# A change to a kernel

A Trainium2 kernel in raw Bass. Each change is traced through the code before it is run; then its result is given, and at the end why.

## The inputs

The reference program's inputs, by name, type and shape:

~~~text
x: float32 [1, 2048, 256]
ctx_1024: float32 [1, 1601, 256]
g_xattn: float32 [1]
g_ffn: float32 [1]
L0_xattn_Wq: float32 [256, 32]
L0_xattn_bq: float32 [32]
L0_xattn_Wk: float32 [256, 32]
L0_xattn_bk: float32 [32]
L0_xattn_Wv: float32 [256, 32]
L0_xattn_bv: float32 [32]
L0_xattn_Wo: float32 [32, 256]
L0_xattn_bo: float32 [256]
L0_ffn_router_w: float32 [256, 8]
L0_ffn_router_b: float32 [8]
L0_ffn_w1: float32 [8, 256, 1024]
L0_ffn_b1: float32 [8, 1024]
L0_ffn_w2: float32 [8, 1024, 256]
L0_ffn_b2: float32 [8, 256]
~~~

## The kernel

This version passes the check below. Parts that the changes do not touch are left out, as marked.

~~~python
from contextlib import ExitStack
import numpy as np
import concourse.bass as bass
from concourse import mybir
F32 = mybir.dt.float32
F32R = mybir.dt.float32r
BF16 = mybir.dt.bfloat16
F16 = mybir.dt.float16
I32 = mybir.dt.int32
U32 = mybir.dt.uint32
ALU = mybir.AluOpType
ACT = mybir.ActivationFunctionType
AX = mybir.AxisListType
P = 128
S = 2048
D = 256
KEYS = 1601
NH = 8
HD = 4
# ... lines 20 to 22 left out
EPS = 1e-5
SCALE = 1.0 / np.sqrt(np.float32(D / NH))
QT = S // P
NC = 4
CT = QT // NC
CW = CT * P
NKT = -(-KEYS // P)
FULLKT = KEYS // P
KREST = KEYS - FULLKT * P
HG = 4
NG = NH // HG
KB = [(0, 512), (512, 512), (1024, 512), (1536, KREST)]
NKB = len(KB) * NG
MAXW = 401
MAXSTEP = 400
QUARTERS = 4
UQ = 2
UW = UQ * P
PARTS = CT // UQ
PER_CHUNK = NG * PARTS
UNITS = NC * PER_CHUNK
TILES = UQ * 2 * QUARTERS
# ... lines 45 to 47 left out
KROW_M = 24
# ... lines 49 to 54 left out
KD = D // P
# ... lines 56 to 62 left out
C_ID, C_LOW, C_GRP = 0, 128, 256
C_MASK = 384
C_HEAD = 389
# ... lines 66 to 92 left out
def build(nc, x, ctxt, g_x, g_f, Wq, bq, Wk, bk, Wv, bv, Wo, bo, rw, rb, w1, b1, w2, b2, cf, cdigits, out, x2d):
# ... lines 94 to 101 left out
    with es:
        def sb(name, shape, dt=F32):
            return es.enter_context(nc.sbuf_tensor(name, shape, dt))
        def sem(name):
            return es.enter_context(nc.semaphore(name))
        cst = sb("cst", [P, C_END])
        digits = sb("digits", [P, STEPS, WAYS], I32)
        ident = cst[:, C_ID:C_ID + P]
        ident_bf = sb("ident_bf", [P, P], BF16)
# ... lines 111 to 115 left out
        tg = sb("tg", [P, 2])
# ... lines 117 to 126 left out
        def ar(name, shape, dt=F32):
            return arena.enter_context(nc.sbuf_tensor(name, shape, dt))
        kpad = ar("kpad", [P, NG, 2, KEYS], BF16)
        vp = ar("vp", [P, NKT, NG, HG, 32])
        qrows = ar("qrows", [P, NG, S], BF16)
        xs = ar("xs", [P, QT, D])
        qfull = ar("qfull", [P, NG, CW], BF16)
        xn = ar("xn", [P, CT, D])
        xnT = ar("xnT", [P, KD, CW])
        xf = ar("xf", [P, 2, CW])
        c1 = ar("c1", [P, CW], BF16)
        t1 = ar("t1", [P, CW])
        c2 = ar("c2", [P, CW], BF16)
        krows = ar("krows", [P, 2, CW], BF16)
        osb = ar("osb", [P, NG, CW])
# ... lines 142 to 149 stand in the diff
        bias_sb = ar("bias_sb", [1, 3 * 32])
        wqr = ar("wqr", [P, KD, NG, P])
        wkr = ar("wkr", [P, KD, NG, P])
        bqkr = ar("bqkr", [1, 2 * NG, P])
        biasqk = ar("biasqk", [P, 2 * NG])
        biasneg = ar("biasneg", [P, 2 * NG])
        wo_sb = ar("wo_sb", [NH * HD, D])
# ... lines 157 to 165 stand in the diff
        mhalfp = ar("mhalfp", [P, CT])
        b1_sb = ar("b1_sb", [E * NF, P])
        with nc.sbuf_tensor("ctx_sb", [P, NKT, D], F32) as ctx_sb, nc.sbuf_tensor("ctxT", [P, KD, KEYS], F32) as ctxT:
            pass
        probs = ar("probs", [P, PROBS, HG, UW])
        x2 = ar("x2", [P, CT, D])
        x2T = ar("x2T", [P, KD, CW])
        onT = ar("onT", [NH * HD, CW])
# ... lines 174 to 216 left out
        ps = es.enter_context(nc.psum_tensor("ps", [P, 8, 512], F32))
        PV, JOB = 7, 2
        CTX_BANKS = (0, 1, 3, 6)
        job = ps[:, JOB, :]
        s_cst, s_wts, s_gate, s_rwts, s_b1, s_b2 = [sem(n) for n in ("consts_in", "weights_in", "gates_in", "router_in", "b1_in", "b2_in")]
        s_x = [sem(f"x_in{c}") for c in range(NC)]
        s_ctx = [sem(f"ctx_in{c}") for c in range(4)]
        s_zero, s_wrep, s_tg, s_bob, s_bf = [sem(n) for n in ("zeroed", "weights_spread", "tanh_done", "bo_scaled", "consts_cast")]
        s_biasp, s_bias = sem("bias_psum"), sem("bias_ready")
        s_ct, s_ctt, s_ctt1 = sem("ctx_transposed"), sem("ctx_taken_low_half"), sem("ctx_taken_high_half")
        s_kp = sem("k_projected")
        s_v, s_vp = sem("v_transposed"), sem("v_ready")
        s_st1, s_mv1, s_ve1, s_rs1, s_xn = [sem(n) for n in ("ln1_stats", "ln1_mean_var", "ln1_var_eps", "ln1_rstd", "ln1_out")]
        s_st2, s_mv2, s_ve2, s_rs2, s_x2 = [sem(n) for n in ("ln2_stats", "ln2_mean_var", "ln2_var_eps", "ln2_rstd", "ln2_out")]
        s_xb = sem("x_plus_bo")
# ... lines 232 to 241 stand in the diff
        s_dve = sem("vector_chain")
        s_rd, s_re, s_sct, s_cnt, s_tot, s_dthr, s_thrb, s_gteq, s_rank, s_pos = [sem(n) for n in (
            "router_shifted", "router_exp", "score_transposed", "tile_counts", "expert_counts", "threshold_diag",
            "threshold_spread", "above_and_equal", "ranks", "positions")]
        s_score, s_dat = sem("router_scores"), sem("score_parts")
        s_oh, s_sl, s_slt, s_idx, s_idxt = [sem(n) for n in ("onehots", "slots", "slots_taken", "indices", "indices_taken")]
        s_ip, s_im, s_ig = sem("put_indices"), sem("middle_indices"), sem("get_indices")
        s_gat, s_tr, s_th, s_tl = sem("rows_gathered"), sem("rows_transposed"), sem("rows_high"), sem("rows_low")
        s_w1in = [sem(f"w1_in_half{h}") for h in range(2)]
        s_w2in = [sem(f"w2_in_half{h}") for h in range(2)]
        s_w1h, s_w1l, s_w2h, s_w2l = [sem(n) for n in ("w1_high", "w1_low", "w2_high", "w2_low")]
        s_hit = sem("slot_tiles_hit")
        s_W1, s_hf, s_hh, s_hl = sem("up_done"), sem("h_ready"), sem("h_high"), sem("h_low")
        s_dn, s_bi, s_eo, s_put = sem("down_steps"), sem("b2_added"), sem("expert_out"), sem("rows_added")
# ... lines 256 to 258 left out
        def at_least(eng, s, n):
            if isinstance(n, int) and n <= 0:
                return
            eng.wait_ge(s, n)
        def apart(eng, s, n):
            at_least(eng, s, n)
            if not isinstance(n, int):
                eng.nop(nofuse=True)
        def unit(u):
            c, r = divmod(u, PER_CHUNK)
            return c, r // PARTS, r % PARTS, r
        def tiles_by(u, i):
            return min(TILES * UNITS, TILES * (u + 1) + TILES * (i + 1 + 2 * LEAD) // (2 * NKT))
        def act_bank(n):
            return n % 3
        def dve_bank(n):
            return 3 + 2 * (n % 2)
        def band(p):
# ... lines 277 to 285 stand in the diff
            return BLOCKS.index(("q", 0, g)) + 1 if c == 0 else NKB + NG * c + g + 1
        def split_rest(eng, op, n, half, w):
            apart(eng, s_rows, n)
            apart(eng, s_c1, n + 1)
            apart(eng, s_xf, n + 1)
            op.tensor_tensor(t1[:, 0:w], xf[:, half, 0:w], c1[:, 0:w], ALU.add).then_inc(s_t1, 1)
        def split_rows(eng, op, n, w, dst):
            apart(eng, s_c2, n + 1)
            op.tensor_tensor(dst, t1[:, 0:w], c2[:, 0:w], ALU.add).then_inc(s_rows, 1)
        @block.sync
        def _(sp):
            sp.sem_inc(s_x2st, 16)
# ... lines 298 to 302 left out
            for j in range(3):
                sp.dma_start(ctx_sb[:, 4 * j:4 * j + 4, :], ctx_v[:, 4 * j:4 * j + 4, :]).then_inc(s_ctx[j], 16)
                if j == 0:
                    sp.dma_start(xs[:, 0:CT, :], x_v[:, 0:CT, :]).then_inc(s_x[0], 16)
            sp.dma_start(ctx_sb[0:KREST, FULLKT, :], ctxt[0, FULLKT * P:KEYS, :]).then_inc(s_ctx[3], 16)
            for c in range(1, NC):
                sp.dma_start(xs[:, CT * c:CT * c + CT, :], x_v[:, CT * c:CT * c + CT, :]).then_inc(s_x[c], 16)
# ... lines 310 to 312 left out
            sp.dma_start(wo_sb[:, :], Wo).then_inc(s_rwts, 16)
# ... lines 314 to 318 left out
            def load_w1(e, half):
                a = FF // 2 * half
                sp.dma_start(w1raw[:, :, a:a + FF // 2], w1_v[:, e, :, a:a + FF // 2]).then_inc(s_w1in[half], 16)
            def load_w2(e, half):
                a = NF // 2 * half
                sp.dma_start(w2raw[:, a:a + NF // 2, :], w2_v[:, e, a:a + NF // 2, :]).then_inc(s_w2in[half], 16)
# ... lines 325 to 327 left out
            with sp.Fori(0, NC) as c:
                sp.wait_ge(s_x1, c + 1)
                sp.dma_start(out_v[:, bass.ts(c, CT), :], xs[:, bass.ts(c, CT), :]).then_inc(s_out1, 16)
                sp.wait_ge(s_x2, c + 1)
                sp.dma_start(x2_v[:, bass.ts(c, CT), :], x2[:, :, :]).then_inc(s_x2st, 16)
            for e in range(1, E):
# ... lines 334 to 338 left out
                for half in range(2):
# ... lines 340 to 342 left out
                    load_w2(e, half)
            sp.wait_ge(s_out1, 16 * NC)
            sp.wait_ge(s_x2st, 16 * (NC + 1))
            sp.wait_ge(s_put, 16 * NT * E)
        @block.gpsimd
        def _(pool):
            nc.gpsimd.memset(mhalfp[:, :], -0.5)
# ... lines 350 to 369 stand in the diff
                at_least(pool, s_kpad1, b - 1)
# ... lines 371 to 383 stand in the diff
                at_least(pool, s_X, KD * c)
                pool.wait_ge(s_x2st, 16 * (c + 1))
                pool.wait_ge(s_rs2, c + 1)
                for t in range(CT):
                    last = nc.gpsimd.tensor_scalar(x2[:, t, :], xs[:, CT * c + t, :], mv2[:, t, 0:1], rstd2[:, t:t + 1],
                                                   ALU.subtract, ALU.mult)
                last.then_inc(s_x2, 1)
            def first_weights():
                for pair in range(PAIRS):
# ... lines 393 to 398 left out
                    nc.gpsimd.tensor_tensor(w1l[:, :, a:a + 2 * P], w1raw[:, :, a:a + 2 * P],
                                            w1h[:, :, a:a + 2 * P].bitcast(F32), ALU.subtract).then_inc(s_w1l, 1)
                    pool.wait_ge(s_w2h, pair + 1)
                    nc.gpsimd.tensor_tensor(w2l[:, f:f + 2, :], w2raw[:, f:f + 2, :],
                                            w2h[:, f:f + 2, :].bitcast(F32), ALU.subtract).then_inc(s_w2l, 1)
# ... lines 404 to 420 stand in the diff
                apart(pool, s_tr, KD * e)
                apart(pool, s_ig, e + 1)
                for t in range(NT):
                    nc.gpsimd.indirect_dma_start(
                        out=toks[:, t, :], out_offset=None, in_=x2d,
                        in_offset=bass.IndirectOffsetOnAxis(ap=idx_get[:, t:t + 1], axis=0)).then_inc(s_gat, 16)
            def keep_put(e):
                at_least(pool, s_put, 16 * NT * e)
# ... lines 429 to 435 left out
            def scatter(e):
                for t in range(NT):
                    apart(pool, s_eo, NT * e + t + 1)
                    nc.gpsimd.indirect_dma_start(
                        out=out_rows, out_offset=bass.IndirectOffsetOnAxis(ap=idx_put[:, t:t + 1], axis=0),
                        in_=eo[:, t, :], in_offset=None, compute_op=ALU.add).then_inc(s_put, 16)
# ... lines 442 to 444 left out
            nc.gpsimd.tensor_tensor(res[:, :, :], score[:, :, :], dat[:, :, :, 2], ALU.subtract).then_inc(s_dat, 1)
# ... lines 446 to 448 left out
            nc.gpsimd.tensor_tensor(dat[:, :, :, 4], res[:, :, :], dat[:, :, :, 3], ALU.subtract).then_inc(s_dat, 1)
            pool.wait_ge(s_x2st, 16 * (NC + 1))
# ... lines 451 to 453 left out
            pool.wait_ge(s_out1, 16 * NC)
# ... lines 455 to 462 left out
        def _(act):
            def take(dst, src, s):
                return nc.scalar.activation(dst, src, ACT.Copy).then_inc(s, 1)
            def qk_bias(n, half, kind, g, w, bank, s_ready, cnt_ready):
# ... lines 467 to 473 left out
                nc.scalar.activation(c1[:, 0:w], ps[:, bank, 0:w], ACT.Identity, bias=biasneg[:, col:col + 1],
                                     scale=cst[:, mask:mask + 1]).then_inc(s_c1, 1)
                nc.scalar.activation(xf[:, half, 0:w], ps[:, bank, 0:w], ACT.Identity, bias=bias).then_inc(s_xf, 1)
# ... lines 477 to 485 left out
            def split_middle(n, kind, w):
# ... lines 487 to 489 left out
                nc.scalar.activation(c2[:, 0:w], t1[:, 0:w], ACT.Copy, scale=cst[:, mask:mask + 1]).then_inc(s_c2, 1)
            act.wait_ge(s_cst, 16)
            nc.scalar.activation(ident_bf[:, :], ident, ACT.Copy).then_inc(s_bf, 1)
            for j in range(4):
# ... lines 494 to 500 left out
                if j == 2:
                    for k in range(KD):
                        act.wait_ge(s_T, k + 1)
# ... lines 504 to 511 left out
            nc.scalar.activation(tg[:, :], gates[:, :], ACT.Tanh).then_inc(s_tg, 1)
            def pad_k1(j):
                lo, w = KB[j]
                act.wait_ge(s_rows, 5 + j + 1)
                for b in range(2):
                    last = nc.scalar.activation(kpad[:, 1, b, lo:lo + w], krows[:, j % 2, 0:w], ACT.Copy,
                                                scale=cst[:, C_HEAD + b:C_HEAD + b + 1])
                last.then_inc(s_kpad1, 1)
            taken = [0]
            def next_bank():
                taken[0] += 1
                return act_bank(taken[0] - 1)
# ... lines 524 to 533 left out
            def exp(u, kt, p):
                w = kt_rows(kt)
                step = NKT * u + kt
                act.wait_ge(s_sc, 2 * step + p + 1)
                if p == 0:
                    at_least(act, s_pv, step + 1 - PROBS)
                out_p = probs[0:w, step % PROBS, 2 * p:2 * p + 2, :].rearrange("p h q -> p (h q)")
                nc.scalar.activation(out_p, ps[0:w, next_bank(), :], ACT.Exp, scale=float(SCALE)).then_inc(s_ex, 1)
            def take_o(u):
                c, g, h, r = unit(u)
# ... lines 544 to 549 stand in the diff
            def take_X(c, k, bank):
                act.wait_ge(s_X, KD * c + k + 1)
                take(x2T[:, k, :], ps[:, bank, :], s_Xt)
# ... lines 553 to 567 stand in the diff
                        k = Q_AT.index((r, kt))
                        n = NKB + NG * (c + 1) + k
                        qk_bias(n, k, "q", k, CW, next_bank(), s_Q, NG * (c + 1) + k + 1)
                    if c + 1 < NC and (r, kt - 2) in Q_AT:
                        split_middle(NKB + NG * (c + 1) + Q_AT.index((r, kt - 2)), "q", CW)
                    if c > 0 and (r, kt) in X2_AT:
                        take_X(c - 1, X2_AT.index((r, kt)), next_bank())
            take_o(UNITS - 1)
# ... lines 576 to 590 left out
            for e in range(E):
# ... lines 592 to 603 left out
                for t in range(NT):
# ... lines 605 to 607 left out
                    nc.scalar.activation(eo[:, t, :], biased[:, t, :], ACT.Copy, scale=gall[:, e, t:t + 1]).then_inc(s_eo, 1)
        @block.vector
        def _(dve):
# ... lines 611 to 630 left out
            for j in range(2):
                for g in range(NG):
                    last = nc.vector.tensor_copy(
                        bqkr[:, NG * j + g, :].rearrange("p (h j d) -> p h j d", h=HG, d=HD)[:, :, 0:6, :],
                        bias_sb[:, 32 * j + 16 * g:32 * j + 16 * g + 16].rearrange("p (h d) -> p h d", d=HD).unsqueeze(2).to_broadcast([1, HG, 6, HD]))
            last.then_inc(s_wrep, 1)
            dve.wait_ge(s_biasp, 1)
            nc.vector.tensor_copy(biasqk[:, 0:NG], job[:, 0:NG])
            nc.vector.tensor_scalar(biasneg[:, 0:NG], job[:, 0:NG], cst[:, C_MASK:C_MASK + 1], None, ALU.mult)
# ... lines 640 to 698 stand in the diff
                lo, w = KB[j]
                split(j, j % 2, w, 2, krows[:, j % 2, 0:w])
                dve.wait_ge(s_rows, j + 1)
                for b in range(2):
# ... lines 703 to 708 stand in the diff
                taken[0] += 1
                return dve_bank(taken[0] - 1)
            def max_tile(n):
                u, j = divmod(n, TILES)
# ... lines 713 to 736 stand in the diff
                dve.wait_ge(s_S, n + 1)
                nc.vector.reciprocal(rec[:, :, :], sums[:, :, :, HD]).then_inc(s_rec, 1)
                if g == 0:
                    at_least(dve, s_N, c)
                dve.wait_ge(s_rec, n + 1)
# ... lines 742 to 748 stand in the diff
                                               ALU.mult, ALU.add).then_inc(s_x1, 1)
            def w1_low(e, pair):
                a = 2 * P * pair
                dve.wait_ge(s_w1h, PAIRS * e + pair + 1)
                nc.vector.tensor_tensor(w1l[:, :, a:a + 2 * P], w1raw[:, :, a:a + 2 * P],
                                        w1h[:, :, a:a + 2 * P].bitcast(F32), ALU.subtract).then_inc(s_w1l, 1)
            def w2_split(e, pair):
# ... lines 756 to 760 left out
                nc.vector.tensor_tensor(w2l[:, f:f + 2, :], w2raw[:, f:f + 2, :],
                                        w2h[:, f:f + 2, :].bitcast(F32), ALU.subtract).then_inc(s_w2l, 1)
            def take_L(c, bank):
                dve.wait_ge(s_R, c + 1)
                nc.vector.tensor_tensor(lg[:, CT * c:CT * c + CT, :], ps[:, bank, 0:CT * E].rearrange("p (t e) -> p t e", e=E),
                                        rbb[:, :].unsqueeze(1).to_broadcast([P, CT, E]), ALU.add).then_inc(s_lg, 1)
            dve.wait_ge(s_zero, 2)
            for n in range(TILES):
                max_tile(n)
# ... lines 770 to 779 stand in the diff
                c, g, h, r = unit(u)
                for kt in range(NKT):
                    for p in range(2):
# ... lines 783 to 810 stand in the diff
            nc.vector.tensor_copy(grp_bf[:, :], cst[:, C_GRP:C_GRP + P])
            nc.vector.tensor_copy(ones_bf[:, :], cst[:, C_ONE:C_ONE + P])
# ... lines 813 to 821 stand in the diff
            dve.wait_ge(s_lg, NC)
            dve.wait_ge(s_out1, 16 * NC)
            dve.wait_ge(s_x2st, 16 * (NC + 1))
            link(nc.vector.tensor_reduce(rmax[:, :], lg[:, :, :], AX.X, ALU.max))
            nc.vector.tensor_tensor(rex[:, :, :], lg[:, :, :], rmax[:, :].unsqueeze(2).to_broadcast([P, QT, E]),
                                    ALU.subtract).then_inc(s_rd, 1)
# ... lines 828 to 835 left out
            nc.vector.tensor_tensor(score[:, :, :], rex[:, :, :].rearrange("p t e -> p e t"),
                                    rsum[:, :].unsqueeze(1).to_broadcast([P, E, QT]), ALU.mult).then_inc(s_score, 1)
# ... lines 838 to 840 left out
            def search_step(b):
                nc.vector.tensor_tensor(cand[:, :].unsqueeze(1), thr[:, :].unsqueeze(1).to_broadcast([P, 1, WAYS]),
                                        digits[:, bass.ds(b, 1), :], ALU.bitwise_or).then_inc(s_dve, 1)
# ... lines 844 to 849 left out
                nc.vector.scalar_tensor_tensor(met[:, :], ps[:, 1, 0:WAYS], float(TOPK), cand[:, :].bitcast(F32),
                                               ALU.is_ge, ALU.mult).then_inc(s_dve, 1)
                dve.wait_ge(s_dve, base + 3 * b + 2)
                nc.vector.tensor_reduce(thr[:, :].bitcast(F32), met[:, :], AX.X, ALU.max).then_inc(s_dve, 1)
# ... lines 854 to 858 left out
            nc.vector.tensor_scalar(dthr[:, :], ident, thr[:, :].bitcast(F32), None, ALU.mult).then_inc(s_dthr, 1)
# ... lines 860 to 879 left out
            nc.vector.scalar_tensor_tensor(pos[:, :], posa[:, :], BIG, posb[:, :], ALU.add, ALU.add).then_inc(s_pos, 1)
# ... lines 881 to 891 left out
            def hits(e):
# ... lines 893 to 896 left out
                nc.vector.tensor_tensor(dat_hit[:, :, :, :], dat[:, e, :, :].unsqueeze(2).to_broadcast([P, QT, NT, 5]),
                                        hit[:, :, :].unsqueeze(3).to_broadcast([P, QT, NT, 5]), ALU.mult).then_inc(s_oh, 1)
            ch = chain[0]
            def slots(e):
# ... lines 901 to 904 left out
                nc.vector.scalar_tensor_tensor(idx_new[:, :], slot[:, :, 0], float(QT), slot[:, :, 1], ALU.mult, ALU.add).then_inc(s_idx, 1)
                nc.vector.tensor_tensor(gsum[:, :], slot[:, :, 2], slot[:, :, 3], ALU.add).then_inc(s_dve, 1)
                dve.wait_ge(s_dve, ch + 2 * e + 1)
                nc.vector.tensor_tensor(gsum[:, :], gsum[:, :], slot[:, :, 4], ALU.add).then_inc(s_dve, 1)
                dve.wait_ge(s_dve, ch + 2 * e + 2)
                nc.vector.tensor_scalar(gall[:, bass.ds(e, 1), :], gsum[:, :].unsqueeze(1), tg[:, 1:2], None, ALU.mult)
            def rows_low(e):
                for k in range(KD):
                    dve.wait_ge(s_th, KD * e + k + 1)
                    nc.vector.tensor_tensor(tokl[:, k, :], ps[:, 1 + k, :], tokh[:, k, :].bitcast(F32), ALU.subtract).then_inc(s_tl, 1)
# ... lines 915 to 921 left out
            for e in range(E):
                for f in range(NF):
                    n = NF * e + f
                    dve.wait_ge(s_hf, n + 1)
                    nc.vector.tensor_tensor(h1l[:, f, :], hf[:, f % 2, :], h1h[:, f, :].bitcast(F32), ALU.subtract).then_inc(s_hl, 1)
# ... lines 927 to 940 left out
                for t in range(NT):
# ... lines 942 to 944 left out
                    nc.vector.tensor_tensor(biased[:, t, :], ps[:, 5 + t // 2, a:a + D], b2b[:, e, :], ALU.add).then_inc(s_bi, 1)
        @block.tensor
        def _(pe):
            mm = nc.tensor.matmul
# ... lines 949 to 968 left out
            def transpose_xn(c, k, bank):
                pe.wait_ge(s_xn, c + 1)
                for t in range(CT):
                    last = nc.tensor.transpose(ps[:, bank, P * t:P * t + P], xn[:, t, P * k:P * k + P], ident)
                last.then_inc(s_T, 1)
# ... lines 974 to 1005 left out
            def next_act(reader):
                n = len(act_readers)
                if n >= 3:
                    pe.wait_ge(*act_readers[n - 3])
                act_readers.append(reader)
                return act_bank(n)
            def next_dve(reader):
                n = len(dve_readers)
                if n >= 2:
                    pe.wait_ge(*dve_readers[n - 2])
                dve_readers.append(reader)
                return dve_bank(n)
            def max_tile(n):
                u, j = divmod(n, TILES)
                c, g, h, r = unit(u)
                t, a, kq = j // (2 * QUARTERS), j // QUARTERS % 2, j % QUARTERS
                if j == 0 and h == 0:
                    pe.wait_ge(s_rows, rows_of(c, g))
                if n < 4:
                    pe.wait_ge(s_kpad0, n + 1)
                    pe.wait_ge(s_xf, 4)
                if (c, g, h, j) == (0, 1, 0, 0):
                    pe.wait_ge(s_kpad1, 4)
                bank = next_dve((s_mr, n + 1))
                lo, q = MAXSTEP * kq, CW * c + UW * h + P * t
                for b in range(2):
# ... lines 1032 to 1041 stand in the diff
                w = kt_rows(kt)
                bank = next_act((s_ex, 2 * (NKT * u + kt) + p + 1))
                for b in range(2):
                    last = mm(ps[0:w, bank, UW * b:UW * b + UW], kpad[band(p), g, b, P * kt:P * kt + w],
                              qfull[band(p), g, UW * h:UW * h + UW], start=True, stop=True)
                last.then_inc(s_sc, 1)
            def pv(u, kt):
                c, g, h, r = unit(u)
# ... lines 1050 to 1058 left out
            def transpose_o(c, g, bank):
                pe.wait_ge(s_o, PER_CHUNK * c + PARTS * (g + 1))
                for t in range(CT):
                    last = nc.tensor.transpose(ps[:, bank, P * t:P * t + P], osb[:, g, P * t:P * t + P], ident)
                last.then_inc(s_S, 1)
            def transpose_back(c, bank):
                pe.wait_ge(s_on, NG * (c + 1))
                for t in range(CT):
# ... lines 1067 to 1076 stand in the diff
                for t in range(CT):
                    last = nc.tensor.transpose(ps[:, bank, P * t:P * t + P], x2[:, t, P * k:P * k + P], ident)
                last.then_inc(s_X, 1)
            def router(c, bank):
                pe.wait_ge(s_Xt, KD * (c + 1))
# ... lines 1082 to 1106 left out
            for u in range(UNITS):
                c, g, h, r = unit(u)
                pe.wait_ge(s_qf, u + 1)
                if (c, r) == (0, PARTS):
                    pe.wait_ge(s_vp, len(KB) * NG)
                for kt in range(NKT):
# ... lines 1113 to 1120 left out
                    elif u > 0:
                        pv(u - 1, NKT - 2 + kt)
                    if kt == PLACE and u + 1 < UNITS:
                        place_max(u + 1)
                    if (r, kt) == O_THIS:
                        transpose_o(c, 0, next_dve((s_on, NG * c + 1)))
                    if c > 0 and (r, kt) == O_LAST:
# ... lines 1128 to 1135 stand in the diff
                    if c + 1 < NC and (r, kt) in Q_AT:
                        k = Q_AT.index((r, kt))
                        q_project(c + 1, k, next_act((s_xf, NKB + NG * (c + 1) + k + 1)))
                    if c > 0 and (r, kt) in X2_AT:
                        k = X2_AT.index((r, kt))
                        transpose_x2(c - 1, k, next_act((s_Xt, KD * (c - 1) + k + 1)))
                    if c > 0 and (r, kt) == ROUTER_AT:
                        router(c - 1, next_dve((s_lg, c)))
            c = NC - 1
            for k in range(NKT - 2, NKT):
                pv(UNITS - 1, k)
            pe.wait_ge(s_ex, 2 * NKT * UNITS)
            for sem_n in dve_readers[-2:]:
                pe.wait_ge(*sem_n)
            transpose_o(c, 1, 3)
# ... lines 1151 to 1157 stand in the diff
            pe.wait_ge(s_score, 1)
            nc.tensor.transpose(ps[:, 0, 0:P], score[:, :, :].rearrange("p e t -> p (e t)"), ident).then_inc(s_sct, 1)
            with pe.Fori(0, TURNS) as turn:
                for j in range(STEPS // TURNS):
                    pe.wait_ge(s_cnt, STEPS // TURNS * turn + j + 1)
                    mm(ps[:, 1, 0:WAYS], grp_bf[:, :], cnt[:, :], start=True, stop=True).then_inc(s_tot, 1)
            pe.wait_ge(s_dthr, 1)
            mm(ps[:, 2, 0:P], cst[:, C_ONE:C_ONE + P], dthr[:, :], start=True, stop=True).then_inc(s_thrb, 1)
            pe.wait_ge(s_gteq, 1)
            mm(ps[:, 3, 0:256], low_bf[:, :], gteq[:, :, :].rearrange("p j n -> p (j n)"), start=True, stop=True)
            mm(ps[:, 4, 0:P], ones_bf[:, :], gteq[:, 0, :], start=True, stop=True).then_inc(s_rank, 1)
# ... lines 1169 to 1199 left out
            def down(e, f, t):
                out_t = ps[:, 5 + t // 2, D * (t % 2):D * (t % 2) + D]
# ... lines 1202 to 1244 left out
~~~

## The check

Each version is built for the chip and then run in the instruction-level simulator with its race detector on. The run must end, and the outputs must be finite and agree with the reference within bounds. A version can fail by a data race, a semaphore race, a deadlock, NaN or inf, wrong values, a read of memory that it has not written, or a refusal by the build. The simulator fills memory that was never written with NaN and refuses most reads of bytes that still belong to an earlier tile.

## Change 1, to the kernel above

~~~diff
--- before.py
+++ after.py
@@ -142,8 +142,8 @@
         rec = ar("rec", [P, CT, HG])
         on = ar("on", [P, CT, NG, HG, HD])
         mparts = ar("mparts", [P, UQ, HG, 32], BF16)
-        mquart = ar("mquart", [P, UQ, 2, 2, QUARTERS])
-        nmax = ar("nmax", [P, UQ, HG])
+        mquart = ar("mquart", [P, 2, UQ, 2, 2, QUARTERS])
+        mneg = ar("mneg", [P, UQ, HG, 32])
         wq_sb = ar("wq_sb", [P, KD, 32])
         wk_sb = ar("wk_sb", [P, KD, 32])
         wv_sb = ar("wv_sb", [P, KD, 32])
@@ -157,9 +157,9 @@
         bob = ar("bob", [P, D])
         rw_sb = ar("rw_sb", [P, KD, E])
         rbb = ar("rbb", [P, E])
-        stats1 = ar("stats1", [P, CT, 6])
-        mv1 = ar("mv1", [P, CT, 2])
-        rstd1 = ar("rstd1", [P, CT])
+        stats1 = ar("stats1", [P, QT, 6])
+        mv1 = ar("mv1", [P, QT, 2])
+        rstd1 = ar("rstd1", [P, QT])
         stats2 = ar("stats2", [P, CT, 6])
         mv2 = ar("mv2", [P, CT, 2])
         rstd2 = ar("rstd2", [P, CT])
@@ -232,10 +232,11 @@
         s_T, s_Tt, s_Q = sem("xn_transposed"), sem("xn_taken"), sem("q_projected")
         s_xf, s_c1, s_t1, s_c2, s_rows, s_kpad0, s_kpad1 = [sem(n) for n in (
             "qk_biased", "qk_high", "qk_rest", "qk_middle", "qk_rows", "k_padded_group0", "k_padded_group1")]
-        s_mm, s_mr, s_nm, s_mhi, s_mp, s_mpl, s_qf = [sem(n) for n in ("max_scores", "max_reduced", "max_negated", "max_high", "max_parts", "max_placed", "q_full")]
+        s_mm, s_mr, s_mp, s_mpl, s_qf = [sem(n) for n in ("max_scores", "max_reduced", "max_parts", "max_placed", "q_full")]
         s_sc, s_ex, s_pv, s_o = sem("scores"), sem("probs_ready"), sem("pv_done"), sem("o_taken")
         s_S, s_rec, s_on = sem("o_transposed"), sem("rowsum_inverse"), sem("o_normalised")
         s_N, s_Nt = sem("o_back"), sem("o_back_taken")
+        s_wt = sem("wo_scaled")
         s_W, s_x1, s_X, s_Xt, s_R, s_lg = [sem(n) for n in ("wo_done", "x1_ready", "x2_transposed", "x2T_taken", "router_done", "logits")]
         s_out1, s_x2st = sem("x1_stored"), sem("x2_stored")
         s_b1p, s_b1t = sem("b1_transposed"), sem("b1_ready")
@@ -277,9 +278,10 @@
             return slice(64 * p, 64 * p + 64)
         EARLY = tiles_by(0, -1) - TILES
         PLACE = 10
-        O_THIS, O_LAST, BACK_AT, WO_AT = (2, 4), (0, 4), (0, 7), (0, 10)
+        O_THIS, O_LAST, BACK_AT, WO_AT = (2, 4), (0, 4), (0, 7), ((0, 10), (0, 12))
         XN_AT, Q_AT = ((0, 9), (0, 11)), ((1, 3), (1, 6))
         X2_AT, ROUTER_AT = ((2, 6), (2, 8)), (2, 11)
+        LN1_AT, LN2_AT = ((0, 0), (0, 1), (0, 2), (0, 3)), ((1, 2), (1, 3), (1, 4), (1, 5))
         FIRST_VALUES, FIRST_KEYS, FIRST_QUERIES = (2, 6, 10, 13), (3, 7), 11
         BLOCKS = [("k", j, 0) for j in range(4)] + [("q", 0, 0)] + [("k", j, 1) for j in range(4)] + [("q", 0, 1)]
         def rows_of(c, g):
@@ -350,20 +352,30 @@
             nc.gpsimd.memset(wqr[:, :, :, :], 0.0)
             nc.gpsimd.memset(wkr[:, :, :, :], 0.0)
             nc.gpsimd.memset(bqkr[:, :, :], 0.0).then_inc(s_zero, 1)
+            nc.gpsimd.memset(mneg[:, :, :, :], 0.0)
             nc.gpsimd.memset(mparts[:, :, :, :], 0.0).then_inc(s_zero, 1)
             nc.gpsimd.memset(vp[:, :, :, :, :], 0.0).then_inc(s_zero, 1)
             pool.wait_ge(s_zero, 3)
             nc.gpsimd.memset(vp[:, :, :, :, HD:HD + 1].rearrange("p k g h d -> p (k g h) d"), 1.0).then_inc(s_zero, 1)
             def rstd(c, mv, rs, s_mv, s_ve, s_rs):
-                apart(pool, s_mv, c + 1)
-                nc.gpsimd.tensor_scalar(rs[:, :], mv[:, :, 1], EPS, None, ALU.add).then_inc(s_ve, 1)
-                apart(pool, s_ve, c + 1)
-                nc.gpsimd.tensor_tensor(rs[:, :], rs[:, :], mhalfp[:, :], ALU.pow).then_inc(s_rs, 1)
+                pool.wait_ge(s_mv, c + 1)
+                nc.gpsimd.tensor_scalar(rs, mv, EPS, None, ALU.add).then_inc(s_ve, 1)
+                pool.wait_ge(s_ve, c + 1)
+                nc.gpsimd.tensor_tensor(rs, rs, mhalfp[:, :], ALU.pow).then_inc(s_rs, 1)
+            def rstd_1(c):
+                rstd(c, mv1[:, CT * c:CT * c + CT, 1], rstd1[:, CT * c:CT * c + CT], s_mv1, s_ve1, s_rs1)
+            def rstd_2(c):
+                rstd(c, mv2[:, :, 1], rstd2[:, :], s_mv2, s_ve2, s_rs2)
             def add_bo(c):
                 apart(pool, s_xn, c + 1)
                 nc.gpsimd.tensor_tensor(xs[:, bass.ts(c, CT), :], xs[:, bass.ts(c, CT), :],
                                         bob[:, :].unsqueeze(1).to_broadcast([P, CT, D]), ALU.add).then_inc(s_xb, 1)
-            rstd(0, mv1, rstd1, s_mv1, s_ve1, s_rs1)
+            def add_wo(c):
+                pool.wait_ge(s_xb, c + 1)
+                pool.wait_ge(s_wt, 2 * (c + 1))
+                rows = xs[:, CT * c:CT * c + CT, :]
+                nc.gpsimd.tensor_tensor(rows, rows, x2[:, :, :], ALU.add).then_inc(s_x1, 1)
+            rstd_1(0)
             for b, (lo, w) in enumerate(KB):
                 split_rest(pool, nc.gpsimd, 5 + b, (5 + b) % 2, w)
                 pool.wait_ge(s_kpad0, 4)
@@ -371,13 +383,16 @@
                 split_rows(pool, nc.gpsimd, 5 + b, w, krows[:, b % 2, 0:w])
             split_rest(pool, nc.gpsimd, 9, 1, CW)
             split_rows(pool, nc.gpsimd, 9, CW, qrows[:, 1, 0:CW])
+            rstd_1(1)
+            rstd_1(2)
             pool.wait_ge(s_bob, 1)
             add_bo(0)
             def ln1_apply(c):
                 at_least(pool, s_T, KD * c)
                 pool.wait_ge(s_rs1, c + 1)
                 for t in range(CT):
-                    last = nc.gpsimd.tensor_scalar(xn[:, t, :], xs[:, CT * c + t, :], mv1[:, t, 0:1], rstd1[:, t:t + 1],
+                    n = CT * c + t
+                    last = nc.gpsimd.tensor_scalar(xn[:, t, :], xs[:, n, :], mv1[:, n, 0:1], rstd1[:, n:n + 1],
                                                    ALU.subtract, ALU.mult)
                 last.then_inc(s_xn, 1)
             def ln2_apply(c):
@@ -404,17 +419,21 @@
             for c in range(NC):
                 n = NKB + NG * (c + 1)
                 if c + 1 < NC:
-                    rstd(c + 1, mv1, rstd1, s_mv1, s_ve1, s_rs1)
+                    if c + 1 == NC - 1:
+                        rstd_1(c + 1)
                     ln1_apply(c + 1)
                     add_bo(c + 1)
+                if c > 0:
+                    add_wo(c - 1)
+                if c + 1 < NC:
                     for g in range(NG):
                         split_rest(pool, nc.gpsimd, n + g, g, CW)
                         split_rows(pool, nc.gpsimd, n + g, CW, qrows[:, g, CW * (c + 1):CW * (c + 2)])
                 if c > 0:
-                    rstd(c - 1, mv2, rstd2, s_mv2, s_ve2, s_rs2)
+                    rstd_2(c - 1)
                     ln2_apply(c - 1)
             first_weights()
-            rstd(NC - 1, mv2, rstd2, s_mv2, s_ve2, s_rs2)
+            rstd_2(NC - 1)
             def gather(e):
                 apart(pool, s_idx, e + 1)
                 nc.gpsimd.tensor_copy(idx_get[:, :], idx_new[:, :]).then_inc(s_ig, 1)
@@ -544,6 +563,17 @@
                 act.wait_ge(s_pv, NKT * (u + 1))
                 at_least(act, s_S, NG * (c - 1) + g + 1)
                 take(osb[:, g, UW * h:UW * h + UW], ps[:, PV, 0:UW], s_o)
+            def q_full(u):
+                c, g, h, r = unit(u)
+                act.wait_ge(s_mpl, u + 1)
+                at_least(act, s_sc, 2 * NKT * (u + 1 - PER_CHUNK))
+                take(qfull[:, g, UW * h:UW * h + UW], ps[:, PV, UW:2 * UW], s_qf)
+            def scale_wo(c, half, bank):
+                act.wait_ge(s_W, 2 * c + half + 1)
+                act.wait_ge(s_x2st, 16 * (c + 1))
+                at_least(act, s_X, KD * c)
+                nc.scalar.activation(x2[:, 2 * half:2 * half + 2, :], ps[:, bank, :].rearrange("p (t d) -> p t d", d=D), ACT.Copy,
+                                     scale=tg[:, 0:1]).then_inc(s_wt, 1)
             def take_N(c, bank):
                 act.wait_ge(s_N, c + 1)
                 take(onT[:, :], ps[0:NH * HD, bank, :], s_Nt)
@@ -553,15 +583,20 @@
             def take_xn(c, k, bank):
                 act.wait_ge(s_T, KD * c + k + 1)
                 take(xnT[:, k, :], ps[:, bank, :], s_Tt)
+            q_full(0)
             for u in range(UNITS):
                 c, g, h, r = unit(u)
                 for kt in range(NKT):
                     exp(u, kt, 0)
+                    if kt == PLACE + 1 and u + 1 < UNITS:
+                        q_full(u + 1)
                     exp(u, kt, 1)
                     if kt == 1 and u > 0:
                         take_o(u - 1)
                     if c > 0 and (r, kt) == BACK_AT:
                         take_N(c - 1, next_bank())
+                    if c > 0 and (r, kt) in WO_AT:
+                        scale_wo(c - 1, WO_AT.index((r, kt)), next_bank())
                     if c + 1 < NC and (r, kt) in XN_AT:
                         take_xn(c + 1, XN_AT.index((r, kt)), next_bank())
                     if c + 1 < NC and (r, kt) in Q_AT:
@@ -640,59 +675,55 @@
             nc.vector.tensor_scalar(biasneg[:, NG:2 * NG], job[:, NG:2 * NG], cst[:, C_MASK + 2:C_MASK + 3], None, ALU.mult)
             nc.vector.tensor_scalar(biasqk[:, NG:2 * NG], job[:, NG:2 * NG], cst[:, C_MASK + 4:C_MASK + 5], None,
                                     ALU.add).then_inc(s_bias, 1)
-            def ln_stats(c, src, st, s_st, ts=range(CT)):
-                for t in ts:
-                    last = nc.vector.bn_stats(st[:, t, :], src(t))
+            def ln1_stats(c, t):
+                if t == 0:
+                    dve.wait_ge(s_x[c], 16)
+                last = nc.vector.bn_stats(stats1[:, CT * c + t, :], xs[:, CT * c + t, :])
                 if t == CT - 1:
-                    last.then_inc(s_st, 1)
-            def ln_aggr(c, st, mv, s_st, s_mv):
-                apart(dve, s_st, c + 1)
+                    last.then_inc(s_st1, 1)
+            def ln1_aggr(c):
+                dve.wait_ge(s_st1, c + 1)
+                for t in range(CT * c, CT * c + CT):
+                    last = nc.vector.bn_aggr(mv1[:, t, :], stats1[:, t, :])
+                last.then_inc(s_mv1, 1)
+            def ln1_apply_first():
+                dve.wait_ge(s_rs1, 1)
                 for t in range(CT):
-                    last = nc.vector.bn_aggr(mv[:, t, :], st[:, t, :])
-                last.then_inc(s_mv, 1)
-            def ln_apply(c, src, dst, mv, rs, s_rs, s_done, ts):
-                if 0 in ts:
-                    dve.wait_ge(s_rs, c + 1)
-                for t in ts:
-                    last = nc.vector.tensor_scalar(dst[:, t, :], src(t), mv[:, t, 0:1], rs[:, t:t + 1], ALU.subtract, ALU.mult)
+                    last = nc.vector.tensor_scalar(xn[:, t, :], xs[:, t, :], mv1[:, t, 0:1], rstd1[:, t:t + 1], ALU.subtract, ALU.mult)
+                last.then_inc(s_xn, 1)
+            def ln2_stats(c, t):
+                if t == 0:
+                    dve.wait_ge(s_x1, c + 1)
+                last = nc.vector.bn_stats(stats2[:, t, :], xs[:, CT * c + t, :])
                 if t == CT - 1:
-                    last.then_inc(s_done, 1)
-            def xs_tile(c):
-                return lambda t: xs[:, bass.ds(CT * c + t, 1), :]
-            def ln1_stats(c, ts=range(CT)):
-                ln_stats(c, xs_tile(c), stats1, s_st1, ts)
-            def ln1_aggr(c):
-                ln_aggr(c, stats1, mv1, s_st1, s_mv1)
-            def ln1_apply(c, ts=range(CT)):
-                if 0 in ts:
-                    at_least(dve, s_T, KD * c)
-                ln_apply(c, xs_tile(c), xn, mv1, rstd1, s_rs1, s_xn, ts)
-            def ln2_stats(c, ts=range(CT)):
-                if 0 in ts:
-                    apart(dve, s_x1, c + 1)
-                ln_stats(c, xs_tile(c), stats2, s_st2, ts)
+                    last.then_inc(s_st2, 1)
             def ln2_aggr(c):
-                ln_aggr(c, stats2, mv2, s_st2, s_mv2)
-            def ln2_apply(c, ts=range(CT)):
-                if 0 in ts:
-                    dve.wait_ge(s_x2st, 16 * (c + 1))
-                ln_apply(c, xs_tile(c), x2, mv2, rstd2, s_rs2, s_x2, ts)
-            FIRST2, LAST2 = range(0, CT // 2), range(CT // 2, CT)
+                dve.wait_ge(s_st2, c + 1)
+                for t in range(CT):
+                    last = nc.vector.bn_aggr(mv2[:, t, :], stats2[:, t, :])
+                last.then_inc(s_mv2, 1)
+            def ln2_apply_last():
+                c = NC - 1
+                dve.wait_ge(s_x2st, 16 * (c + 1))
+                dve.wait_ge(s_rs2, c + 1)
+                for t in range(CT):
+                    last = nc.vector.tensor_scalar(x2[:, t, :], xs[:, CT * c + t, :], mv2[:, t, 0:1], rstd2[:, t:t + 1], ALU.subtract, ALU.mult)
+                last.then_inc(s_x2, 1)
             def split(n, half, w, mask, dst):
                 split_rest(dve, nc.vector, n, half, w)
                 dve.wait_ge(s_t1, n + 1)
                 nc.vector.tensor_scalar(c2[:, 0:w], t1[:, 0:w], cst[:, C_MASK + mask + 1:C_MASK + mask + 2], None, ALU.mult).then_inc(s_c2, 1)
                 split_rows(dve, nc.vector, n, w, dst)
-            dve.wait_ge(s_x[0], 16)
             def take_ctx(j):
                 w = KB[j][1]
                 dve.wait_ge(s_ct, KD * j + 2)
                 nc.vector.tensor_copy(ctxT[:, 1, 512 * j:512 * j + w], ps[:, CTX_BANKS[(KD * j + 1) % 4], 0:w]).then_inc(s_ctt1, 1)
-            ln1_stats(0)
+            for t in range(CT):
+                ln1_stats(0, t)
             take_ctx(0)
             ln1_aggr(0)
             take_ctx(1)
-            ln1_apply(0)
+            ln1_apply_first()
             for j in range(4):
                 if j < 2:
                     take_ctx(2 + j)
@@ -703,6 +734,16 @@
                     last = nc.vector.tensor_scalar(kpad[:, 0, b, lo:lo + w], krows[:, j % 2, 0:w],
                                                    cst[:, C_HEAD + b:C_HEAD + b + 1], None, ALU.mult)
                 last.then_inc(s_kpad0, 1)
+                if j == 0:
+                    for t in range(CT):
+                        ln1_stats(1, t)
+                if j == 1:
+                    ln1_aggr(1)
+                    ln1_stats(2, 0)
+                if j == 2:
+                    for t in range(1, CT):
+                        ln1_stats(2, t)
+            ln1_aggr(2)
             split(4, 0, CW, 0, qrows[:, 0, 0:CW])
             taken = [0]
             def next_bank():
@@ -713,24 +754,17 @@
                 t, a, kq = j // (2 * QUARTERS), j // QUARTERS % 2, j % QUARTERS
                 dve.wait_ge(s_mm, n + 1)
                 b = next_bank()
-                nc.vector.tensor_reduce(mquart[:, t, a, :, kq], ps[:, b:b + 2, 0:MAXW], AX.X, ALU.max).then_inc(s_mr, 1)
+                nc.vector.tensor_reduce(mquart[:, u % 2, t, a, :, kq], ps[:, b:b + 2, 0:MAXW], AX.X, ALU.max).then_inc(s_mr, 1)
                 if j == TILES - 1:
                     max_parts(u)
             def max_parts(u):
                 dve.wait_ge(s_mr, TILES * (u + 1))
-                nc.vector.tensor_reduce(nmax[:, :, :].rearrange("p t (b a) -> p t a b", a=2), mquart[:, :, :, :, :], AX.X, ALU.max,
-                                        negate=True).then_inc(s_nm, 1)
-                dve.wait_ge(s_nm, u + 1)
                 at_least(dve, s_mpl, u)
-                nc.vector.tensor_copy(mparts[:, :, :, KROW_M], nmax[:, :, :]).then_inc(s_mhi, 1)
-                dve.wait_ge(s_mhi, u + 1)
-                nc.vector.tensor_tensor(mparts[:, :, :, KROW_M + 1], nmax[:, :, :], mparts[:, :, :, KROW_M], ALU.subtract).then_inc(s_mp, 1)
-            def q_full(u):
-                c, g, h, r = unit(u)
-                dve.wait_ge(s_mpl, u + 1)
-                at_least(dve, s_sc, 2 * NKT * (u + 1 - PER_CHUNK))
-                a = CW * c + UW * h
-                nc.vector.tensor_tensor(qfull[:, g, UW * h:UW * h + UW], ps[:, next_bank(), 0:UW], qrows[:, g, a:a + UW], ALU.add).then_inc(s_qf, 1)
+                def spread(t, row):
+                    return t[:, :, :, row].rearrange("p t (b a) -> p t a b", a=2)
+                nc.vector.tensor_reduce(spread(mparts, KROW_M), mquart[:, u % 2, :, :, :, :], AX.X, ALU.max, negate=True)
+                nc.vector.tensor_reduce(spread(mparts, KROW_M + 1), mquart[:, u % 2, :, :, :, :], AX.X, ALU.max)
+                nc.vector.tensor_reduce(spread(mneg, KROW_M + 1), mquart[:, u % 2, :, :, :, :], AX.X, ALU.max, negate=True).then_inc(s_mp, 1)
             def normalise(c, g, bank):
                 n = NG * c + g
                 sums = ps[:, bank, :].rearrange("p (t h r) -> p t h r", t=CT, h=HG)
@@ -742,7 +776,7 @@
                 nc.vector.tensor_tensor(on[:, :, g, :, :], sums[:, :, :, 0:HD],
                                         rec[:, :, :].unsqueeze(3).to_broadcast([P, CT, HG, HD]), ALU.mult).then_inc(s_on, 1)
             def residual(c, bank):
-                dve.wait_ge(s_W, c + 1)
+                dve.wait_ge(s_W, 2 * (c + 1))
                 dve.wait_ge(s_xb, c + 1)
                 rows = xs[:, CT * c:CT * c + CT, :]
                 nc.vector.scalar_tensor_tensor(rows, ps[:, bank:bank + 2, :].rearrange("p b (t d) -> p (b t) d", d=D), tg[:, 0:1], rows,
@@ -770,10 +804,7 @@
                 if n == 10:
                     dve.wait_ge(s_tg, 1)
                     nc.vector.tensor_scalar(bob[:, :], bob[:, :], tg[:, 0:1], None, ALU.mult).then_inc(s_bob, 1)
-            for n in range(TILES, TILES + 2):
-                max_tile(n)
-            q_full(0)
-            for n in range(TILES + 2, TILES + EARLY):
+            for n in range(TILES, TILES + EARLY):
                 max_tile(n)
             dve.wait_ge(s_rwts, 64)
             for u in range(UNITS):
@@ -783,28 +814,19 @@
                         i = 2 * kt + p
                         for n in range(tiles_by(u, i - 1), tiles_by(u, i)):
                             max_tile(n)
-                    if kt == PLACE and u + 1 < UNITS:
-                        q_full(u + 1)
                     if (r, kt) == O_THIS:
                         normalise(c, 0, next_bank())
                     if c > 0 and (r, kt) == O_LAST:
                         normalise(c - 1, 1, next_bank())
-                    if c > 0 and (r, kt) == WO_AT:
-                        residual(c - 1, next_bank())
-                    if c > 0 and r == 1 and kt == 1:
-                        ln2_stats(c - 1, FIRST2)
-                    if c > 0 and r == 1 and kt == 2:
-                        ln2_stats(c - 1, LAST2)
-                    if c > 0 and r == 1 and kt == 3:
+                    if c > 0 and (r, kt) in LN2_AT:
+                        ln2_stats(c - 1, LN2_AT.index((r, kt)))
+                    if c > 0 and (r, kt - 1) == LN2_AT[-1]:
                         ln2_aggr(c - 1)
                     if c > 0 and (r, kt) == ROUTER_AT:
                         take_L(c - 1, next_bank())
-                    if c + 1 < NC and r == 0 and kt == 0:
-                        dve.wait_ge(s_x[c + 1], 16)
-                        ln1_stats(c + 1, FIRST2)
-                    if c + 1 < NC and r == 0 and kt == 1:
-                        ln1_stats(c + 1, LAST2)
-                    if c + 1 < NC and r == 0 and kt == 2:
+                    if c + 1 == NC - 1 and (r, kt) in LN1_AT:
+                        ln1_stats(c + 1, LN1_AT.index((r, kt)))
+                    if c + 1 == NC - 1 and (r, kt - 1) == LN1_AT[-1]:
                         ln1_aggr(c + 1)
             c = NC - 1
             nc.vector.tensor_copy(low_bf[:, :], cst[:, C_LOW:C_LOW + P])
@@ -813,9 +835,10 @@
             nc.vector.tensor_copy(iota_b[:, :], cst[:, C_IOTA:C_IOTA + P])
             normalise(c, 1, 3)
             residual(c, 5)
-            ln2_stats(c)
+            for t in range(CT):
+                ln2_stats(c, t)
             ln2_aggr(c)
-            ln2_apply(c)
+            ln2_apply_last()
             dve.wait_ge(s_b1p, 1)
             nc.vector.tensor_copy(b1T[:, :], ps[:, PV, 0:E * NF]).then_inc(s_b1t, 1)
             take_L(c, 2)
@@ -1032,10 +1055,17 @@
                     last = mm(ps[:, bank + b, 0:MAXW], qrows[band(b), g, q:q + P], kpad[band(b), g, a, lo:lo + MAXW], start=True, stop=True)
                 last.then_inc(s_mm, 1)
             def place_max(u):
+                c, g, h, r = unit(u)
+                q = CW * c + UW * h
                 pe.wait_ge(s_mp, u + 1)
-                bank = next_dve((s_qf, u + 1))
+                at_least(pe, s_qf, u)
+                mm(ps[:, PV, UW:2 * UW], ident_bf[:, :], qrows[:, g, q:q + UW], start=True, stop=False, skip_group_check=True)
                 for t in range(UQ):
-                    last = mm(ps[:, bank, P * t:P * t + P], mparts[:, t, :, :].rearrange("p h r -> p (h r)"), ident_bf[:, :], start=True, stop=True)
+                    out_t = ps[:, PV, UW + P * t:UW + P * t + P]
+                    mm(out_t, mparts[:, t, :, :].rearrange("p h r -> p (h r)"), ident_bf[:, :], start=False, stop=False, skip_group_check=True)
+                for t in range(UQ):
+                    out_t = ps[:, PV, UW + P * t:UW + P * t + P]
+                    last = mm(out_t, mneg[:, t, :, :].rearrange("p h r -> p (h r)"), ident, start=False, stop=True, skip_group_check=True)
                 last.then_inc(s_mpl, 1)
             def scores(u, kt, p):
                 c, g, h, r = unit(u)
@@ -1067,10 +1097,10 @@
                     last = nc.tensor.transpose(ps[0:NH * HD, bank, P * t:P * t + P],
                                                on[:, t, :, :, :].rearrange("p g h d -> p (g h d)"), ident)
                 last.then_inc(s_N, 1)
-            def wo(c, bank):
+            def wo(c, half, bank):
                 pe.wait_ge(s_Nt, c + 1)
-                for t in range(CT):
-                    last = mm(ps[:, bank + t // 2, D * (t % 2):D * (t % 2) + D], onT[:, P * t:P * t + P], wo_sb[:, :], start=True, stop=True)
+                for t in range(2 * half, 2 * half + 2):
+                    last = mm(ps[:, bank, D * (t % 2):D * (t % 2) + D], onT[:, P * t:P * t + P], wo_sb[:, :], start=True, stop=True)
                 last.then_inc(s_W, 1)
             def transpose_x2(c, k, bank):
                 pe.wait_ge(s_x2, c + 1)
@@ -1128,8 +1158,9 @@
                         transpose_o(c - 1, 1, next_dve((s_on, NG * c)))
                     if c > 0 and (r, kt) == BACK_AT:
                         transpose_back(c - 1, next_act((s_Nt, c)))
-                    if c > 0 and (r, kt) == WO_AT:
-                        wo(c - 1, next_dve((s_x1, c)))
+                    if c > 0 and (r, kt) in WO_AT:
+                        half = WO_AT.index((r, kt))
+                        wo(c - 1, half, next_act((s_wt, 2 * (c - 1) + half + 1)))
                     if c + 1 < NC and (r, kt) in XN_AT:
                         k = XN_AT.index((r, kt))
                         transpose_xn(c + 1, k, next_act((s_Tt, KD * (c + 1) + k + 1)))
@@ -1151,7 +1182,8 @@
             pe.wait_ge(s_b1, 16)
             nc.tensor.transpose(ps[:, PV, 0:E * NF], b1_sb[:, :], cst[0:E * NF, C_ID:C_ID + E * NF]).then_inc(s_b1p, 1)
             transpose_back(c, 4)
-            wo(c, 5)
+            wo(c, 0, 5)
+            wo(c, 1, 6)
             for k in range(KD):
                 transpose_x2(c, k, k)
             router(c, 2)
~~~

### Trace

1. The hunks, in order.
- Buffers: `mquart` gains a leading 2, `nmax` goes, `mneg` (fp32) arrives, and the LN1 statistics grow to QT columns.
- Semaphores: `s_nm` and `s_mhi` go, `s_wt` arrives. `WO_AT` becomes a pair; `LN1_AT` and `LN2_AT` are added.
- GpSimd: memset of `mneg`, static `rstd_1`/`rstd_2`, and a new `add_wo`.
- ScalarE: new `q_full`, reading `ps[:, PV, UW:2 * UW]`, and new `scale_wo`, writing `x2`.
- VectorE: earlier LN1 statistics, three reductions in `max_parts`; `q_full` leaves, and `residual` stays for the last chunk only.
- TensorE: `place_max` writes bank PV = 7, and `wo` is split in halves on ScalarE banks.

2. Buffers. `mquart` doubles from 32 to 64 fp32 per partition, `mneg` holds 2·4·32·4 = 1024 bytes, and the statistics add 12·(6+2+1)·4 = 432 bytes. The growth is small, and the total cannot be formed because many allocations are left out.

3. `mneg` initialisation. Is it zeroed before use? Its memset precedes that of `mparts`, which raises `s_zero` to 2, and VectorE executes `dve.wait_ge(s_zero, 2)` before its first tile. Each Q7 core takes Pool instructions in FIFO order, so completion of the second memset on all cores covers the first. Closed.

4. LN1. VectorE runs statistics for chunk 0, then chunk 1 after j = 0, `ln1_aggr(1)` at j = 1, chunk 2 over j = 1 and 2, and `ln1_aggr(2)`. Thus `s_st1` reads 1, 2, 3 at the three waits and `s_mv1` becomes 3. Pool calls `rstd_1(0)`, then 1 and 2 after split 9. Chunk 3 has its statistics at c = 2, r = 0, kt 0..3, its aggregation at kt = 4, and `rstd_1(3)` in Pool's c = 2 trip. Every count matches. `add_bo(c)` overwrites `xs` only after `s_xn`, which depends on those statistics. Closed.

5. The maxima. The reductions put bf16(-m) in row 24 of `mparts`, bf16(m) in row 25, and fp32 -m in row 25 of `mneg`. The sum in row 25 is bf16(m) - m, so rows 24 and 25 together give -m, as the removed subtraction did. Only the third reduction raises `s_mp`; it follows the other two on VectorE's FIFO queue. Unit u+1 waits `s_mpl >= u+1` before overwriting. The bf16 output of a max reduction loses no accumulation, because max selects an element; whether the builder objects to the dtype is not shown. The arithmetic is sound.

6. `x2` as scratch. Does `scale_wo(c)` overwrite live rows? It waits `s_x2st >= 16*(c+1)`: the initial 16 plus c stores, so store c-1 has ended. It also waits `s_X >= KD*c`, so transposes of chunk c-1 are done. `add_wo(c)` needs both halves (`s_wt >= 2*(c+1)`) and raises `s_x1`. `ln2_apply(c)` overwrites `x2` only after `s_rs2`, which follows statistics gated on `s_x1`. Closed. For c = 3, `residual` waits `s_W >= 8`; six halves in the loop plus two at the end give 8, and its banks 5 and 6 match `wo(c, 0, 5)` and `wo(c, 1, 6)`.

7. Bank rotation. `wo` takes `next_act` and `scale_wo` takes `next_bank()` at the same points, (0,10) and (0,12). XN points (0,9) and (0,11) do not collide with them. On VectorE, both `q_full`'s and the loop `residual`'s bank draws vanish with the matching `next_dve` calls. The order still matches.

8. Deadlock. Pool's `add_wo(c-1)` waits for unit r = 0, kt = 12, and only afterwards splits queries, first demanded at (1,5). `place_max(u+1)` waits `s_mp` and `s_qf >= u+1`, the latter raised by `q_full(u)` before unit u's scores. ScalarE's `q_full(u+1)` at kt = 11 waits `s_mpl`, issued by TensorE at kt = 10. No cycle appears.

9. Bank 7. `take_o` reads `ps[:, PV, 0:UW]` after `s_pv >= NKT*(u+1)`, so the P·V sum of a whole unit lives in columns 0..255 of bank 7. The loop issues `pv(u - 1, NKT - 2 + kt)` at kt 0 and 1, so `pv` trails by two tiles and `pv(u, 0..)` runs from kt = 2. At kt = 10 of unit 0, tiles 0..8 have been accumulated or are about to be. Then `place_max(1)` writes columns 256..511 of the same bank. Formerly it took a VectorE bank through `next_dve`.

10. Does ScalarE read bank 7 while TensorE writes it? After kt = 10, TensorE continues with scores(11,0), scores(11,1) and `pv(0, 9)`, without any printed wait on `s_qf`; the only new one, `at_least(pe, s_qf, u)`, sits in the next `place_max`. The body of `pv` is partly left out, but the diff does not touch it, and before the change `s_qf` had nothing to do with bank 7. ScalarE at kt = 11 runs exp(11,0), then `q_full(1)`: `act.wait_ge(s_mpl, u + 1)` and a copy from `ps[:, PV, UW:2 * UW]`, then exp(11,1).

11. Could the score ring hold TensorE back? With three banks, scores(11,1) waits for a reader no later than exp(10,1), whatever extra take sits between. `pv(0, 9)` needs the probabilities of tile 9, finished earlier on ScalarE. Neither depends on `q_full(1)`. So TensorE's write of columns 0..255 and ScalarE's read of columns 256..511 are unordered, in the same bank and all four quadrants. The Trainium skill, on the PSUM page, says that two engines in one bank × quadrant at once collide even on disjoint columns, with no arbitration. The start, `q_full(0)`, is harmless: scores of unit 0 wait `s_qf >= 1` before any P·V. From unit 0, kt = 11 on, the conflict repeats for each of the 15 later placements.

12. The written bits. The first product of `place_max` has `start=True` and covers 128 partitions. The PSUM page states that such a matmul clears the bits over the whole 2 KiB bank in the quadrants written. For unit 0 the open P·V group then loses its bits after tile 8; if tile 9 comes without a start flag, it overwrites the sum. The softmax would keep only the last four of 13 tiles, numerator and row sum alike: finite but wrong. `skip_group_check=True` silences a check and changes no bit. The flags of `pv` are in left-out lines, though a sum over 13 tiles needs accumulation there.

13. Weighing. The layer-norm, maxima, `x2` and rotation changes hold. Two faults come from putting the placed queries in bank 7. The unordered ScalarE read against TensorE's P·V writes arises during unit 0 and would stop the run under the race detector; the wiped partial sums would show only when outputs are compared. The forecast is a PSUM bank conflict, with wrong values behind it if the conflict goes unreported.

Verdict before the run: it fails with a data race (chance of passing: 10 in 100).

### Result

The version failed with a data race.

~~~text
PsumBankConflict: PSUM bank conflict (core 0): Activation READ(ps) and the earlier PE WRITE(ps) both use PSUM bank 7, partitions 0-31, and nothing orders them: the earlier instruction is PE instruction #253 and engine Activation is only synchronized with PE instructions through #250.
Prior Instruction I-4531 :  PE Matmult wait:S[probs_ready]>=20 out=[dt.float32@ps_set+3584:[[4096, 32], [1, 256]]] in=[dt.float32@probs_set+3072:[[6144, 128], [1, 256]], dt.float32@vp_set+2304:[[3328, 128], [1, 32]]] start_tensor_calc=False stop_tensor_calc=False tile_size=(128, 32) tile_position=(0, 0) 
Current Instruction I-897 : ACT Activation wait:S[max_placed]>=2 out=[dt.bfloat16@qfull_set+256:[[1024, 128], [1, 256]]] in=[dt.float32@ps_set+3840:[[4096, 128], [1, 256]], 0, 1, 0] func=ActivationFunctionType.Copy  update:S[q_full]++1
~~~

## Trying a fix

Steps 9 to 12 found it: PE #253, waiting `probs_ready` >= 20, is `pv(0, 9)` at offset 3584; Activation, waiting `max_placed` >= 2, is `q_full(1)` at 3840. A repair must take later placements out of bank 7, which also spares the P·V written bits.

~~~diff
--- before.py
+++ after.py
@@ -564,9 +564,9 @@
                 at_least(act, s_S, NG * (c - 1) + g + 1)
                 take(osb[:, g, UW * h:UW * h + UW], ps[:, PV, 0:UW], s_o)
-            def q_full(u):
+            def q_full(u, bank):
                 c, g, h, r = unit(u)
                 act.wait_ge(s_mpl, u + 1)
                 at_least(act, s_sc, 2 * NKT * (u + 1 - PER_CHUNK))
-                take(qfull[:, g, UW * h:UW * h + UW], ps[:, PV, UW:2 * UW], s_qf)
+                take(qfull[:, g, UW * h:UW * h + UW], ps[:, bank, UW:2 * UW], s_qf)
             def scale_wo(c, half, bank):
                 act.wait_ge(s_W, 2 * c + half + 1)
@@ -584,12 +584,12 @@
                 act.wait_ge(s_T, KD * c + k + 1)
                 take(xnT[:, k, :], ps[:, bank, :], s_Tt)
-            q_full(0)
+            q_full(0, PV)
             for u in range(UNITS):
                 c, g, h, r = unit(u)
                 for kt in range(NKT):
                     exp(u, kt, 0)
-                    if kt == PLACE + 1 and u + 1 < UNITS:
-                        q_full(u + 1)
                     exp(u, kt, 1)
+                    if kt == PLACE and u + 1 < UNITS:
+                        q_full(u + 1, next_bank())
                     if kt == 1 and u > 0:
                         take_o(u - 1)
@@ -1059,11 +1059,11 @@
                 q = CW * c + UW * h
                 pe.wait_ge(s_mp, u + 1)
-                at_least(pe, s_qf, u)
-                mm(ps[:, PV, UW:2 * UW], ident_bf[:, :], qrows[:, g, q:q + UW], start=True, stop=False, skip_group_check=True)
+                bank = next_act((s_qf, u + 1)) if u > 0 else PV
+                mm(ps[:, bank, UW:2 * UW], ident_bf[:, :], qrows[:, g, q:q + UW], start=True, stop=False, skip_group_check=True)
                 for t in range(UQ):
-                    out_t = ps[:, PV, UW + P * t:UW + P * t + P]
+                    out_t = ps[:, bank, UW + P * t:UW + P * t + P]
                     mm(out_t, mparts[:, t, :, :].rearrange("p h r -> p (h r)"), ident_bf[:, :], start=False, stop=False, skip_group_check=True)
                 for t in range(UQ):
-                    out_t = ps[:, PV, UW + P * t:UW + P * t + P]
+                    out_t = ps[:, bank, UW + P * t:UW + P * t + P]
                     last = mm(out_t, mneg[:, t, :, :].rearrange("p h r -> p (h r)"), ident, start=False, stop=True, skip_group_check=True)
                 last.then_inc(s_mpl, 1)
~~~

Placements 1 to 15 now use ScalarE's three-bank ring, and the `s_qf` reader protects each bank before reuse. Both engines draw after the two score halves of kt 10 and before the `WO_AT` take, so bank numbers should match. Placement 0 stays in bank 7, finished before any P·V. The draw order on TensorE likely follows the left-out score lines. A wrong value or a later race hidden by the first message remains the main risk. Chance of passing: 77 in 100.

The patched version passed the check.

The run bears out both halves: with placements 1 to 15 on ScalarE's ring the conflict is gone and the outputs agree; the version was not run on a chip. It confirms the draw order, which the forecast guessed from left-out lines.

It cures. Each of placements 1 to 15 takes one slot of ScalarE's three-bank ring. "must take later placements out of bank 7" is too strong: a wait of TensorE for `s_qf` >= u + 2 after the scores of kt 11 and before `pv(u, 9)`, with `start=False` in placements 1 to 15, would likely do (not run). It rests on the left-out flags of `pv`: its first product in each quadrant must have cleared the bank's bits. In the failing version the wait could not stand directly after `place_max(u + 1)`: `q_full(u + 1)` comes after `exp(u, 11, 0)`, whose scores TensorE would not yet have issued, so both engines would wait for ever.

## Why change 1 failed

The deciding rule comes from the PSUM page of the Trainium skill: accesses by two engines are kept apart by bank and quadrant, so disjoint columns do not help. Before the change, `next_dve` kept the placement out of the bank of the open sum.

A chip would be harmed: overlapping accesses raise `PSUM_COLLISION` and can return wrong data, by that page (not run).

The trace in hindsight. Steps 9 to 11 decided it, and they hold.

Steps 9, 10 and 12 leaned on the left-out body of `pv`. The message confirms tile 9, the 256 columns and `start_tensor_calc=False`. By the PSUM page, the second fault of step 12 therefore also stands: `start=True` clears the open sum's bits (not run). The patched version lacks it: placements 1 to 15 open a ring bank, and placement 0 is copied out of bank 7 before any P·V.

Step 5's bf16 output and the shared `add_wo`, `scale_wo` and LN1 lines ran in the patched version. Step 8's finding of no cycle stays untested for the failing order.

To carry over. When a matmul result moves into a spare half of a PSUM bank, check whether the other half holds an open accumulation: a reader on another engine must be ordered against every write to that bank and quadrant, and a `start=True` there clears the open sum's bits.
